# A change to a kernel

A Trainium2 kernel in raw Bass. Each change is traced through the code before it is run; then its result is given, and at the end why.

## The inputs

From the reference program:

~~~python
kernel_name = 'mk_adj_preln_d4_adj_r2_c59c73'
~~~

The reference program's inputs, by name, type and shape:

~~~text
x: float32 [64, 128, 128]
adj: int32 [64, 128, 128]
nodemask: float32 [64, 128]
L0_gnn_W: float32 [128, 128]
L0_gnn_b: float32 [128]
L0_gnn_a: float32 [256]
L1_gnn_W1: float32 [128, 128]
L1_gnn_b1: float32 [128]
L1_gnn_W2: float32 [128, 128]
L1_gnn_b2: float32 [128]
L1_gnn_Wu: float32 [128, 256]
L1_gnn_bu: float32 [128]
L2_gnn_W: float32 [128, 128]
L2_gnn_a_w: float32 [8, 256]
L2_gnn_a_b: float32 [8]
L3_gnn_W1: float32 [64, 128]
L3_gnn_b1: float32 [64]
L3_gnn_g1: float32 [64]
L3_gnn_be1: float32 [64]
L3_gnn_W2: float32 [1, 64]
L3_gnn_b2: float32 [1]
L3_gnn_Wg: float32 [128, 128]
L3_gnn_bg: float32 [128]
L3_gnn_gg: float32 [128]
L3_gnn_beg: float32 [128]
L3_gnn_Wt: float32 [128, 256]
L3_gnn_bt: float32 [128]
~~~

## The kernel

This version passes the check below. Parts that the changes do not touch are left out, as marked.

~~~python
from contextlib import ExitStack
import numpy as np
import concourse.bass as bass
from concourse import mybir
ALU = mybir.AluOpType
ACT = mybir.ActivationFunctionType
F32 = mybir.dt.float32
BF16 = mybir.dt.bfloat16
I32 = mybir.dt.int32
AX = mybir.AxisListType
B, N, C = 64, 128, 128
G = 4
QUADS = B // G
QC = G * N
# ... lines 15 to 23 left out
HID = C // 2
BIAS = 12
MAXED = (0, 2)
def done(n):
    return n + 1 + BIAS
def constants():
# ... lines 30 to 41 left out
    slab, half, step, node = np.meshgrid(MAXED, range(2), range(8), range(N), indexing="ij")
    other = (node + 1 + 8 * slab + 32 * half + step) % N
    ends = (np.arange(N)[:, None] == node.reshape(1, -1)) * 1.0 + (np.arange(N)[:, None] == other.reshape(1, -1))
# ... lines 45 to 57 left out
def build(nc, a, out):
    with ExitStack() as ctx:
        k = Parts()
        k.a = a
        k.sb = lambda c, name, shape, dt: c.enter_context(nc.sbuf_tensor(name, shape, dt))
        k.ps = lambda c, name, shape, dt=F32: c.enter_context(nc.psum_tensor(name, shape, dt))
        k.sem = lambda name: ctx.enter_context(nc.semaphore(name))
        sb = lambda name, shape, dt=F32: k.sb(ctx, name, shape, dt)
# ... lines 66 to 91 left out
        k.wgT = sb("l3_wgT", [C, C])
        k.wtT = sb("l3_wtT", [C, 2, C])
        k.bt = sb("l3_bt_bc", [N, C])
# ... lines 95 to 101 left out
def phase_load(nc, k, a):
    with ExitStack() as ctx:
# ... lines 104 to 112 left out
        ps = k.ps(ctx, "w_ps", [N, 8, 512])
        loaded, turned, copied, folded, spread = (k.sem(n) for n in (
            "w_loaded", "w_turned", "w_copied", "w_folded", "w_spread"))
        n_load = [0]
        DEPTH = 4
        ring = k.sb(ctx, "adj_ring", [N, DEPTH, QC], I32)
# ... lines 119 to 131 left out
        with nc.Block() as block:
            @block.sync
            def _(sp):
                def load(dst, src):
                    sp.dma_start(dst, src).then_inc(loaded, 16)
                    n_load[0] += 1
# ... lines 138 to 166 left out
            def _(act):
                for g in range(QUADS):
                    if g >= DEPTH:
                        act.wait_ge(masked, g - DEPTH + 1)
                        act.wait_ge(x_in[g % DEPTH], 16 * (g // DEPTH))
                    act.dma_start(ring[:, g % DEPTH, :].rearrange("n (b c) -> n b c", c=N),
                                  a["adj"][g * G:(g + 1) * G].rearrange("b n m -> n b m")).then_inc(adj_in[g % DEPTH], 16)
                    act.dma_start(k.x[:, g * QC:(g + 1) * QC].rearrange("n (b c) -> n b c", c=C),
                                  a["x"][g * G:(g + 1) * G].rearrange("b n c -> n b c")).then_inc(x_in[g % DEPTH], 16)
            @block.tensor
            def _(pe):
                pe.wait_ge(loaded, 16 * n_load[0])
                for i, (_, rows, _) in enumerate(turns):
                    last = nc.tensor.transpose(ps[:, i // 4, (i % 4) * N:(i % 4) * N + rows], raw[0:rows, i, :],
                                               k.ident[0:rows, 0:rows])
                for s in (0, 1):
                    nc.tensor.transpose(ps[:, 3, s * HEADS:(s + 1) * HEADS], a2raw[:, s * C:(s + 1) * C],
                                        k.ident[0:HEADS, 0:HEADS])
                nc.tensor.transpose(ps[:, 3, N:N + B], nmraw[:, :], k.ident[0:B, 0:B]).then_inc(turned, 1)
                pe.wait_ge(copied, 1)
                nc.tensor.matmul(ps[:, 4, 0:2], w0T[:, :], acol[:, :], start=True, stop=True)
                nc.tensor.matmul(ps[:, 5, 0:2 * HEADS], l2wT[:, :], aT[:].rearrange("c s h -> c (s h)"), start=True, stop=True)
                nc.tensor.matmul(ps[:, 6, 0:2], b0mat[:, :], acol[:, :], start=True, stop=True).then_inc(folded, 1)
# ... lines 190 to 224 left out
def phase_norm(nc, k, layer):
    with ExitStack() as ctx:
        sb = lambda name: k.sb(ctx, f"n{layer}_{name}", [N, B], F32)
        msum, mdif, squares, within, apart, ve, sd = (sb(n) for n in (
            "mean_sum", "mean_dif", "squares", "within", "apart", "var_eps", "std"))
        halves, parts, eps_added, rooted = k.norm_sems
        with nc.Block() as block:
            @block.vector
            def _(dve):
                mean = (k.stats[:, :, 1], k.stats[:, :, 4])
                summed = (k.stats[:, :, 2], k.stats[:, :, 5])
# ... lines 236 to 248 left out
            def _(act):
                act.wait_ge(eps_added, layer + 1)
                nc.scalar.activation(sd[:, :], ve[:, :], ACT.Sqrt).then_inc(rooted, 1)
# ... lines 252 to 262 left out
def phase_gat(nc, k):
    phase_norm(nc, k, 0)
    with ExitStack() as ctx:
        sb = lambda name, shape, dt=F32: k.sb(ctx, "g_" + name, shape, dt)
# ... lines 267 to 276 left out
        psT, psH, psE, psD, psO = (k.ps(ctx, "g_" + n, [N, QC]) for n in ("psT", "psH", "psE", "psD", "psO"))
        sem = lambda name: k.sem("g_" + name)
        transposed, relued, h_mm, h_ready, e_mm, e_copied, leaky, negmax, expd = (sem(n) for n in (
            "transposed", "relued", "h_mm", "h_ready", "e_mm", "e_copied", "leaky", "negmax", "expd"))
        ex_turned, exT_ready, recip, scaled, out_mm, added = (sem(n) for n in (
# ... lines 282 to 293 left out
        with nc.Block() as block:
            @block.gpsimd
            def _(pool):
                for s in (k.centered, k.normed):
                    pool.sem_inc(s, BIAS)
                def step(g, p):
                    pool.wait_ge(transposed, done(g - 2))
                    normalize(nc, k, pool, xn[:, p, :], 0, g)
                with pool.Fori(0, QUADS // 2) as t:
                    for u in (0, 1):
                        step(2 * t + u, u)
            @block.tensor
            def _(pe):
# ... lines 307 to 314 left out
                def slot(g, p, exists):
# ... lines 316 to 349 left out
            def _(act):
# ... lines 351 to 356 left out
                def slot(g, p, exists):
# ... lines 358 to 375 left out
            def _(dve):
                for s in (h_ready, leaky, negmax, exT_ready, recip, scaled, added):
                    dve.sem_inc(s, BIAS)
                def slot(g, p, exists):
# ... lines 380 to 397 left out
                    if exists(4):
# ... lines 399 to 401 left out
                        for i in range(G):
                            xs = k.x[:, bass.ds((m * G + i) * C, C)]
# ... lines 404 to 422 left out
def phase_maxpass(nc, k):
    phase_norm(nc, k, 1)
    with ExitStack() as ctx:
        sb = lambda name, shape, dt=F32: k.sb(ctx, "m_" + name, shape, dt)
# ... lines 427 to 435 left out
        both = sb("both", [C, QC])
# ... lines 437 to 440 left out
        psF, psTT, psC, psU = (k.ps(ctx, "m_" + n, [N, QC]) for n in ("psF", "psTT", "psC", "psU"))
        psS = k.ps(ctx, "m_psS", [N, 4, 512])
        sem = lambda name: k.sem("m_" + name)
# ... lines 444 to 447 left out
        selected, reduced, merged, summed, mT_ready, u_mm, added = (sem(n) for n in (
# ... lines 449 to 452 left out
        def quads(eng, quad):
            quad(0, 0, False, True)
            with eng.Fori(0, QUADS // 2 - 1) as t:
                for u in (0, 1):
                    quad(2 * t + (u + 1), 1 - u, True, True)
            quad(QUADS - 1, 1, True, False)
        with nc.Block() as block:
            @block.sync
            def _(sp):
                sp.dma_start(sel[:, :], k.a["c_sel"]).then_inc(consts, 16)
                sp.dma_start(nhot[:, :], k.a["c_nhot"]).then_inc(consts, 16)
                sp.wait_ge(consts, 32)
            @block.gpsimd
            def _(pool):
                def step(g, p):
                    pool.wait_ge(transposed, done(g - 2))
                    normalize(nc, k, pool, xn[:, p, :], 1, g)
                with pool.Fori(0, QUADS // 2) as t:
                    for u in (0, 1):
                        step(2 * t + u, u)
# ... lines 473 to 593 left out
            def _(dve):
# ... lines 595 to 631 left out
                def update(g):
                    dve.wait_ge(u_mm, done(g))
                    xs = k.x[:, bass.ds(g * QC, QC)]
# ... lines 635 to 680 left out
def phase_heads(nc, k):
    phase_norm(nc, k, 2)
    with ExitStack() as ctx:
        sb = lambda name, shape, dt=F32: k.sb(ctx, "a_" + name, shape, dt)
# ... lines 685 to 706 left out
        psF, psA, psO = (k.ps(ctx, "a_" + n, [N, QC]) for n in ("psF", "psA", "psO"))
        psE = k.ps(ctx, "a_psE", [N, 2, HC])
        sem = lambda name: k.sem("a_" + name)
        grounded, consts, cleared, transposed, relued, h_mm, h_ready, s_mm, s_split = (sem(n) for n in (
            "grounded", "consts", "cleared", "transposed", "relued", "h_mm", "h_ready", "s_mm", "s_split"))
        placed, e_mm, e_copied, leaky, negmax, expd = (sem(n) for n in (
            "placed", "e_mm", "e_copied", "leaky", "negmax", "expd"))
        recip, scaled, att_mm, att_ready, out_mm, added = (sem(n) for n in (
# ... lines 715 to 728 left out
        with nc.Block() as block:
# ... lines 730 to 747 left out
            def _(pool):
# ... lines 749 to 752 left out
                def slot(g, p, i, behind, ahead):
                    n = g * G + i
                    if behind(3):
                        at = (i - 3) % G
                        pool.wait_ge(recip, done(n - 3))
                        per_head = ex[:, at, :].rearrange("n (h j) -> n h j", j=N)
                        nc.gpsimd.tensor_tensor(per_head, per_head, rz[:, at, :].unsqueeze(2).broadcast_to([N, HEADS, N]),
                                                ALU.mult).then_inc(scaled, 1)
                    if i == 1 and ahead(2):
                        normal(g + 2, p)
# ... lines 763 to 766 left out
            def _(pe):
# ... lines 768 to 780 left out
                def hidden(g):
# ... lines 782 to 785 left out
                def slot(g, p, i, behind, ahead):
# ... lines 787 to 822 left out
            def _(act):
# ... lines 824 to 829 left out
                def hidden(g, p):
# ... lines 831 to 833 left out
                def slot(g, p, i, behind, ahead):
                    n = g * G + i
                    if behind(2):
# ... lines 837 to 841 left out
                        for h in range(HEADS):
                            last = nc.scalar.activation(ex[:, at, b(h)], eu[:, i % 2, b(h)], ACT.Exp,
                                                        bias=nmx[:, i % 2, h:h + 1], accum_out=zs[:, at, h:h + 1])
# ... lines 845 to 857 left out
            def _(dve):
# ... lines 859 to 880 left out
                def finish(g):
                    dve.wait_ge(out_mm, done(g * G + (G - 1)))
                    xs = k.x[:, bass.ds(g * QC, QC)]
# ... lines 884 to 886 left out
                def slot(g, p, i, behind, ahead):
# ... lines 888 to 900 left out
                    if behind(1):
                        m = n - 1
                        dve.wait_ge(e_copied, done(m))
                        nc.vector.scalar_tensor_tensor(out=eu[:, odd, :], in0=psE[:, odd, :], scalar=0.01, in1=eu[:, odd, :],
                                                       op0=ALU.mult, op1=ALU.add).then_inc(leaky, 1)
                        dve.wait_ge(leaky, done(m))
                        dve.wait_ge(expd, done(m - 2))
                        nc.vector.tensor_reduce(nmx[:, odd, :], eu[:, odd, :].rearrange("n (h j) -> n h j", j=N), AX.X, ALU.max,
                                                negate=True).then_inc(negmax, 1)
# ... lines 910 to 915 left out
DUP = N + HID
SLABS = 4
DS = 8
HALF = DS * N
SC = 2 * HALF
NMAX = len(MAXED)
TAIL = HALF - HID
def phase_pairs(nc, k, a, out):
    phase_norm(nc, k, 3)
    with ExitStack() as ctx:
        hd = k.sb(ctx, "hd", [C, B * DUP + N], F32)
        alpha = k.sb(ctx, "p_alpha", [N, 1], F32)
        beta = k.sb(ctx, "p_beta", [N, 1], F32)
        diag0 = k.sb(ctx, "p_diag0", [N, 2 * N], F32)
# ... lines 930 to 944 stand in the diff
        hT = k.sb(ctx, "i_hT", [C, 2, QC], F32)
        rest = k.sb(ctx, "i_rest", [N, 2, G * HID], F32)
        psT, psY = k.ps(ctx, "i_psT", [N, QC]), k.ps(ctx, "i_psY", [N, 2, QC])
        sem = lambda name: k.sem("i_" + name)
        consts, transposed, relued, copied, y_mm, high_ready, rest_ready, mid_ready, low_ready = (sem(n) for n in (
            "consts", "transposed", "relued", "copied", "y_mm", "high_ready", "rest_ready", "mid_ready", "low_ready"))
        b = lambda i: slice(i * N, (i + 1) * N)
        part = lambda g, t: split[:, bass.ds(g * (G * 3 * HID), G * 3 * HID)].rearrange("n (b t o) -> n b t o", b=G, t=3)[:, :, t, :]
        rows = lambda v: v.rearrange("n (b o) -> n b o", o=HID)
        def quads(eng, step):
            with eng.Fori(0, QUADS // 2) as t:
                for u in (0, 1):
                    step(2 * t + u, u)
        with nc.Block() as block:
            @block.sync
            def _(sp):
                sp.dma_start(ends[:, :], k.a["c_ends"]).then_inc(consts, 16)
                sp.wait_ge(consts, 16)
            @block.gpsimd
            def _(pool):
                def step(g, p):
                    pool.wait_ge(transposed, done(g - 2))
                    normalize(nc, k, pool, xn[:, p, :], 3, g)
                quads(pool, step)
            @block.tensor
            def _(pe):
                for s in (transposed, y_mm):
                    pe.sem_inc(s, BIAS)
                def step(g, p):
                    pe.wait_ge(k.normed, normalized(3, g))
                    pe.wait_ge(relued, done(g - 1))
                    for i in range(G):
                        last = nc.tensor.transpose(psT[:, b(i)], xn[:, p, b(i)], k.ident[:, :])
                    last.then_inc(transposed, 1)
                    pe.wait_ge(relued, done(g))
                    pe.wait_ge(high_ready, done(g - 2))
                    pe.wait_ge(rest_ready, done(g - 2))
                    for i in range(G):
                        last = nc.tensor.matmul(psY[:, p, i * HID:(i + 1) * HID], hT[:, p, b(i)], k.p1T[:, :], start=True, stop=True)
                    last.then_inc(y_mm, 1)
                quads(pe, step)
            @block.scalar
            def _(act):
                for s in (relued, high_ready):
                    act.sem_inc(s, BIAS)
                def step(g, p):
                    act.wait_ge(transposed, done(g))
                    act.wait_ge(y_mm, done(g - 2))
                    act.wait_ge(copied, done(g - 2))
                    nc.scalar.activation(hT[:, p, :], psT[:, :], ACT.Relu).then_inc(relued, 1)
                    act.wait_ge(y_mm, done(g))
                    nc.scalar.activation(part(g, 0), rows(psY[:, p, 0:G * HID]), ACT.Copy, scale=-1.0).then_inc(high_ready, 1)
                quads(act, step)
            @block.vector
            def _(dve):
                for s in (copied, rest_ready, mid_ready, low_ready):
                    dve.sem_inc(s, BIAS)
                nc.vector.tensor_scalar(p1T2[:, :], k.p1T[:, :], 2.0, None, ALU.mult)
                def step(g, p):
                    dve.wait_ge(relued, done(g))
                    src = hT[:, p, :].rearrange("c (b n) -> c b n", n=N)
                    dst = hd[:, bass.ds(g * (G * DUP), G * DUP)].rearrange("c (b n) -> c b n", n=DUP)
                    nc.vector.tensor_copy(dst[:, :, 0:N], src)
                    nc.vector.tensor_copy(dst[:, :, N:DUP], src[:, :, 0:HID]).then_inc(copied, 1)
                    dve.wait_ge(high_ready, done(g))
                    dve.wait_ge(low_ready, done(g - 2))
                    nc.vector.scalar_tensor_tensor(out=rows(rest[:, p, :]), in0=rows(psY[:, p, 0:G * HID]), scalar=-1.0, in1=part(g, 0),
                                                   op0=ALU.mult, op1=ALU.subtract).then_inc(rest_ready, 1)
                    dve.wait_ge(rest_ready, done(g))
                    nc.vector.tensor_copy(part(g, 1), rows(rest[:, p, :])).then_inc(mid_ready, 1)
                    dve.wait_ge(mid_ready, done(g))
                    nc.vector.tensor_tensor(part(g, 2), rows(rest[:, p, :]), part(g, 1), ALU.subtract).then_inc(low_ready, 1)
                quads(dve, step)
def windows(hd, n, s):
    one = hd[:, bass.ds(n * DUP, N)]
    far = hd[:, bass.ds(n * DUP + (1 + DS * s), N)]
# ... lines 1021 to 1030 stand in the diff
        hsq = sb("hsq", [N, B * SLABS])
        tot = sb("tot", [N, 2])
        fold = sb("fold", [N, N])
        ones = sb("ones", [N, N])
        none = sb("none", [N, HID], BF16)
        weights = sb("weights", [N, 3, 3 * HID], BF16)
# ... lines 1037 to 1041 left out
        sem = lambda name: k.sem("v_" + name)
        cleared, consts, sub_done, psub_done, vabs_done, max_done, one_ready, w_mm, evacuated, squared, totals, folded, algebra, rooted, own_mm = (sem(n) for n in (
            "cleared", "consts", "sub_done", "psub_done", "vabs_done", "max_done", "one_ready", "w_mm", "evacuated", "squared", "totals", "folded", "algebra", "rooted", "own_mm"))
        weighed = sem("weighed")
        stored = [sem(f"stored{s}") for s in range(SLABS)]
# ... lines 1047 to 1055 left out
        with nc.Block() as block:
            @block.sync
            def _(sp):
                sp.dma_start(fold[:, :], k.a["c_fold"]).then_inc(consts, 16)
                sp.wait_ge(consts, 16)
                for s in range(SLABS):
                    sp.sem_inc(stored[s], 16)
                for m in range(B * SLABS):
# ... lines 1064 to 1069 stand in the diff
            def _(pool):
                for s in (weighed, psub_done):
                    pool.sem_inc(s, BIAS)
                def step(n, u):
                    pool.wait_ge(w_mm, done(n * SLABS - (2 * SLABS + 3)))
                    nc.gpsimd.tensor_copy(weights[:, u % 3, :], split[:, bass.ds(n * (3 * HID), 3 * HID)]).then_inc(weighed, 1)
                    one, far = windows(hd, n, SLABS - 1)
                    pool.wait_ge(vabs_done, done(2 * n - 1))
                    pool.wait_ge(w_mm, done((n - 2) * SLABS + 3))
                    nc.gpsimd.tensor_tensor(D[:, home(u, SLABS - 1), :].rearrange("c (h d i) -> c h d i", h=2, i=N), one, far,
                                            ALU.subtract).then_inc(psub_done, 1)
                graphs(pool, step)
            @block.vector
            def _(dve):
                for s in (sub_done, vabs_done, max_done, one_ready):
                    dve.sem_inc(s, BIAS)
# ... lines 1086 to 1089 left out
                def ahead(n, u):
                    nc.vector.tensor_copy(psX[:, u % 2, :], hd[:, bass.ds(n * DUP, N)]).then_inc(one_ready, 1)
                def step(n, u):
                    own = psX[:, u % 2, :].unsqueeze(1).unsqueeze(1).broadcast_to([C, 2, DS, N])
                    def larger(s):
                        dve.wait_ge(w_mm, done((n - 1) * SLABS + s // 2))
                        nc.vector.tensor_tensor(slab(s), own, windows(hd, n, s)[1], ALU.max).then_inc(max_done, 1)
# ... lines 1097 to 1143 left out
            def _(act):
                for s in (evacuated, squared):
                    act.sem_inc(s, BIAS)
                def step(n, u):
                    for at, s in enumerate(ORDER):
                        m = n * SLABS + at
                        buf = (u + at) % 3
                        act.wait_ge(w_mm, done(m))
                        act.wait_ge(stored[s], 16 * n + 16)
                        nc.scalar.activation(hid[:, s, :], psW[:, buf, :], ACT.Identity,
                                             accum_out=hsum[:, bass.ds(m, 1)]).then_inc(evacuated, 1)
                        act.wait_ge(squared, done(m - 2))
                        nc.scalar.activation(junk[:, at % 2, :], psW[:, buf, :], ACT.Square,
                                             accum_out=hsq[:, bass.ds(m, 1)]).then_inc(squared, 1)
                graphs(act, step)
                act.wait_ge(algebra, 5)
                nc.scalar.activation(v[:, 5:6], v[:, 4:5], ACT.Sqrt).then_inc(rooted, 1)
            @block.tensor
            def _(pe):
# ... lines 1163 to 1165 left out
                def step(n, u):
                    pe.wait_ge(weighed, done(n))
                    for at, s in enumerate(ORDER):
# ... lines 1169 to 1185 left out
                        for c in (0, 512):
                            for half in (0, 1):
                                w = width(c, half)
                                last = nc.tensor.matmul(psW[half * HID:half * HID + HID, buf, c:c + w], product[:, :],
                                                        D[:, home(u, s), half * HALF + c:half * HALF + c + w], start=s not in MAXED, stop=True)
                        last.then_inc(w_mm, 1)
                graphs(pe, step)
                pe.wait_ge(totals, 1)
                for part in (0, 1):
                    last = nc.tensor.matmul(psS[:, part:part + 1], fold[:, :], tot[:, part:part + 1], start=True, stop=True)
# ... lines 1196 to 1206 stand in the diff
        negbeta = sb("negbeta", [N, 1])
        linrows = sb("linrows", [N, 1])
        rowbias = sb("rowbias", [N, 1])
# ... lines 1210 to 1216 stand in the diff
        rz = sb("rz", [N, 2])
        ex = sb("ex", [N, 2, N])
        dg = sb("dg", [N, 2, N])
        attT = sb("attT", [N, 2, N])
        hx = sb("hx", [C, 2, N])
        hg = sb("hg", [N, 2, C])
        psR = k.ps(ctx, "s_psR", [N, 2, 512])
        psT, psM, psA, psG = (k.ps(ctx, "s_" + n, [N, 512]) for n in ("psT", "psM", "psA", "psG"))
        sem = lambda name: k.sem("s_" + name)
        consts, cleared, set_up, unfolded, prefilled, arelu_done, vrelu_done, affine_done, leaky_done, p0_mm, p1_mm = (sem(n) for n in (
            "consts", "cleared", "set_up", "unfolded", "prefilled", "arelu_done", "vrelu_done", "affine_done", "leaky_done", "p0_mm", "p1_mm"))
        rows_ready, turned, rot_ready, fwd_ready, m_mm, negmax, expd = (sem(n) for n in (
            "rows_ready", "turned", "rot_ready", "fwd_ready", "m_mm", "negmax", "expd"))
# ... lines 1230 to 1236 stand in the diff
        def graphs(eng, step):
            def peeled(n):
                step(n, n % 2, n // 2, *(0 <= n - lag < B for lag in range(LAGS)))
            for n in range(8):
                peeled(n)
            with eng.Fori(0, (B - 8) // 2) as t:
                for u in (0, 1):
                    step(2 * t + (u + 8), u, t + 4, *(True for lag in range(LAGS)))
            for n in range(B, B + LAGS - 1):
                peeled(n)
        slot = lambda p, s: 2 * p + s // 2
        with nc.Block() as block:
# ... lines 1249 to 1269 stand in the diff
                        sp.wait_ge(p0_mm, done(n))
                        load(2 * n + 4)
                        sp.wait_ge(affine_done, done(2 * n + 1))
                        load(2 * n + 5)
            @block.gpsimd
            def _(pool):
                pool.dma_start(dmask[:, :], k.a["c_dmask"]).then_inc(consts, 16)
                pool.dma_start(linrows[:, :], k.a["c_linrows"]).then_inc(consts, 16)
                for p in range(4):
# ... lines 1279 to 1294 stand in the diff
                nc.vector.memset(dg[:].rearrange("r p c -> r (p c)"), 1.0)
                nc.vector.tensor_tensor(coef[:, 0:1], alpha[:, :], w2, ALU.mult)
                nc.vector.tensor_tensor(coef[:, 1:2], beta[:, :], w2, ALU.mult)
                nc.vector.tensor_scalar(negbeta[:, :], beta[:, :], -1.0, None, ALU.mult)
                nc.vector.memset(place[:].rearrange("r m c -> r (m c)"), 0.0).then_inc(cleared, 1)
                dve.wait_ge(cleared, 1)
                for m, share in ((0, 0.99), (1, 1.0)):
                    nc.vector.tensor_scalar(place[0:HID, m, m:m + 1], k.pcol[0:HID, 3:4], share, None, ALU.mult)
                    nc.vector.tensor_scalar(place[HID:N, m, 2 + m:3 + m], k.pcol[HID:N, 3:4], share, None, ALU.mult)
                nc.vector.tensor_scalar(linear[0:HID, 0:1], coef[0:HID, 0:1], 0.01, None, ALU.mult)
                nc.vector.tensor_scalar(linear[HID:N, 2:3], coef[HID:N, 0:1], 0.01, None, ALU.mult)
                nc.vector.tensor_scalar(dg[:, 0, :], dg[:, 0, :], coef[:, 1:2], None, ALU.mult).then_inc(set_up, 1)
                dve.wait_ge(consts, 32)
                dve.wait_ge(unfolded, 1)
                nc.vector.scalar_tensor_tensor(out=rowbias[:, :], in0=psA[:, 1:2], scalar=linrows[:, 0:1], in1=k.pcol[:, 4:5],
                                               op0=ALU.mult, op1=ALU.add).then_inc(set_up, 1)
# ... lines 1311 to 1317 stand in the diff
                    if zero:
                        dve.wait_ge(loaded[slot(p, 1)], 16 * t + 16)
                        dve.wait_ge(p0_mm, done(n - 1))
                        nc.vector.tensor_scalar(hid[:, 1, :], h[:, slot(p, 1), 1, :], alpha[:, 0:1], negbeta[:, 0:1],
                                                ALU.mult, ALU.max).then_inc(vrelu_done, 1)
                    if two:
                        m = n - 2
                        dve.wait_ge(turned, done(m))
                        if four:
                            dve.wait_ge(written[p], 16 * (t - 1))
                        nc.vector.tensor_tensor(
                            rot[:, p, :].rearrange("i (s q d) -> i s q d", s=4, q=4),
                            psT[:, :].rearrange("i (d q s) -> i s q d", d=4, q=4)[:, 0:4],
                            dmask[:, :].rearrange("i (s q d) -> i s q d", s=4, q=4), ALU.mult).then_inc(rot_ready, 1)
                    if six:
                        m = n - 6
                        dve.wait_ge(expd, done(m))
                        dve.wait_ge(dg_ready, done(m - 2))
                        nc.vector.reciprocal(rz[:, p:p + 1], zs[:, p:p + 1]).then_inc(recip, 1)
                        dve.wait_ge(recip, done(m))
                        dve.wait_ge(att_mm, done(m - 2))
                        nc.vector.tensor_scalar(dg[:, p, :], k.ident[:, :], rz[:, p:p + 1], None, ALU.mult).then_inc(dg_ready, 1)
                    if five:
                        m = n - 5
                        dve.wait_ge(m_mm, done(m))
                        dve.wait_ge(expd, done(m - 2))
                        nc.vector.tensor_reduce(nmx[:, q:q + 1], psM[:, 0:N], AX.X, ALU.max, negate=True).then_inc(negmax, 1)
                    if zero:
                        leaky(n, 2)
                    if seven:
                        m = n - 7
                        dve.wait_ge(y_ready, done(m))
                        nc.vector.bn_stats(ystats[:, bass.ds(m, 1), :], hy[:, bass.ds(m * C, C)]).then_inc(counted, 1)
                    if six:
                        m = n - 6
                        dve.wait_ge(att_mm, done(m))
                        dve.wait_ge(y_mm, done(m - 2))
                        nc.vector.tensor_copy(attT[:, p, :], psA[:, 0:N]).then_inc(att_ready, 1)
                    if zero:
# ... lines 1357 to 1365 stand in the diff
                for s in (arelu_done, affine_done, rows_ready, expd, hg_ready, y_ready):
                    act.sem_inc(s, BIAS)
# ... lines 1368 to 1374 stand in the diff
                    if zero:
                        act.wait_ge(loaded[slot(p, 0)], 16 * t + 16)
                        act.wait_ge(p0_mm, done(n - 1))
                        nc.scalar.activation(hid[:, 0, :], h[:, slot(p, 0), 0, :], ACT.Relu, bias=beta[:, 0:1],
                                             scale=alpha[:, 0:1]).then_inc(arelu_done, 1)
                    if one:
                        m = n - 1
                        act.wait_ge(p1_mm, done(m))
                        act.wait_ge(turned, done(m - 1))
                        nc.scalar.activation(rows[:, :], psR[:, q, :], ACT.Identity, bias=rowbias[:, 0:1]).then_inc(rows_ready, 1)
                    if zero:
                        act.wait_ge(loaded[slot(p, 2)], 16 * t + 16)
                        affine(n, p, 2)
                    if seven:
                        m = n - 7
                        act.wait_ge(y_mm, done(m))
                        nc.scalar.activation(hy[:, bass.ds(m * C, C)], psA[:, 128:256], ACT.Identity,
                                             bias=k.pcol[:, 5:6]).then_inc(y_ready, 1)
                    if zero:
                        affine(n, p, 3)
                    if five:
                        m = n - 5
                        act.wait_ge(hg_mm, done(m))
                        act.wait_ge(y_mm, done(m - 2))
                        nc.scalar.activation(hg[:, q, :], psG[:, 0:C], ACT.Copy).then_inc(hg_ready, 1)
                        act.wait_ge(negmax, done(m))
                        act.wait_ge(att_mm, done(m - 2))
                        act.wait_ge(recip, done(m - 2))
                        nc.scalar.activation(ex[:, q, :], psM[:, 0:N], ACT.Exp, bias=nmx[:, q:q + 1],
                                             accum_out=zs[:, q:q + 1]).then_inc(expd, 1)
                graphs(act, step)
            @block.tensor
            def _(pe):
                for s in (p0_mm, p1_mm, turned, m_mm, att_mm, hg_mm, y_mm):
                    pe.sem_inc(s, BIAS)
                pe.wait_ge(set_up, 1)
                nc.tensor.matmul(psA[:, 1:2], dg[0:HID, 0, :], dg[0:HID, 1, 0:1], start=True, stop=True).then_inc(unfolded, 1)
                pe.wait_ge(set_up, 2)
                def first(n, p):
                    pe.wait_ge(rows_ready, done(n - 2))
                    pe.wait_ge(arelu_done, done(n))
                    pe.wait_ge(vrelu_done, done(n))
                    for q in range(4):
                        nc.tensor.matmul(psR[32 * q:32 * q + 32, p, :], place[:, 0, :], hid[:, q // 2, (q % 2) * 512:(q % 2) * 512 + 512],
                                         start=True, stop=False)
                    for q in range(4):
                        last = nc.tensor.matmul(psR[32 * q:32 * q + 32, p, :], linear[:, :],
                                                h[:, slot(p, 0), q // 2, (q % 2) * 512:(q % 2) * 512 + 512], start=False, stop=False)
                    last.then_inc(p0_mm, 1)
                def second(m, p):
# ... lines 1425 to 1431 stand in the diff
                    if one:
                        second(n - 1, q)
                    if five:
                        m = n - 5
                        pe.wait_ge(fwd_ready, done(m))
                        pe.wait_ge(expd, done(m - 1))
                        nc.tensor.matmul(psM[:, 0:N], k.ident[:, :], fwd[:, q, :], start=True, stop=False)
                        nc.tensor.matmul(psM[:, 0:N], fwd[:, q, :], k.ident[:, :], start=False, stop=False)
# ... lines 1440 to 1447 stand in the diff
                        pe.wait_ge(expd, done(m))
                        pe.wait_ge(y_ready, done(m - 1))
                        nc.tensor.matmul(psA[:, 0:N], ex[:, p, :], dg[:, p, :], start=True, stop=True).then_inc(att_mm, 1)
                    if zero:
                        first(n, p)
                    if one:
                        m = n - 1
                        pe.wait_ge(rows_ready, done(m))
                        pe.wait_ge(rot_ready, done(m - 1))
                        for d in range(4):
                            last = nc.tensor.transpose(psT[:, d * N:(d + 1) * N], rows[:, d * N:(d + 1) * N], k.ident[:, :])
                        last.then_inc(turned, 1)
                    if six:
                        m = n - 6
                        pe.wait_ge(att_ready, done(m))
# ... lines 1463 to 1482 stand in the diff
                for u in (0, 1):
                    step(2 * t + u, u, t)
# ... lines 1485 to 1491 stand in the diff
                    at[0] += 1
                    ins.then_inc(algebra, 1)
                    dve.wait_ge(algebra, at[0])
                c = lambda i: v[:, i:i + 1]
                gg, beg = k.pcol[:, 6:7], k.pcol[:, 7:8]
                link(nc.vector.bn_aggr(mv[:, :], ystats[:].rearrange("c b s -> c (b s)")))
                link(nc.vector.tensor_scalar(c(0), mv[:, 1:2], EPS, None, ALU.add))
                dve.wait_ge(rooted, 1)
# ... lines 1500 to 1503 left out
                def relu(g, p):
                    dve.wait_ge(scaled, done(g))
                    nc.vector.scalar_tensor_tensor(out=yn[:, p, :], in0=yn[:, p, :], scalar=0.01, in1=yn[:, p, :],
                                                   op0=ALU.mult, op1=ALU.max).then_inc(leaky, 1)
                def step(g, p, t, next=True):
# ... lines 1509 to 1536 stand in the diff
                act.wait_ge(algebra, 2)
                nc.scalar.activation(v[:, 1:2], v[:, 0:1], ACT.Sqrt).then_inc(rooted, 1)
                act.wait_ge(algebra, 6)
                def step(g, p, t):
                    act.wait_ge(u_mm, done(g - 2))
                    nc.scalar.activation(yn[:, p, :], hy[:, bass.ds(g * QC, QC)], ACT.Identity, bias=v[:, 5:6],
                                         scale=v[:, 3:4]).then_inc(scaled, 1)
                quads(act, step)
            @block.tensor
# ... lines 1546 to 1569 stand in the diff
        'L3_gnn_bt']
def kernel(**inputs):
    import numpy as _np
    import concourse.bacc as _bacc
    from concourse import mybir as _mybir
# ... lines 1575 to 1585 left out
~~~

## The check

Each version is built for the chip and then run in the instruction-level simulator with its race detector on. The run must end, and the outputs must be finite and agree with the reference within bounds. A version can fail by a data race, a semaphore race, a deadlock, NaN or inf, wrong values, a read of memory that it has not written, or a refusal by the build. The simulator fills memory that was never written with NaN and refuses most reads of bytes that still belong to an earlier tile.

## Change 1, to the kernel above

~~~diff
--- before.py
+++ after.py
@@ -930,15 +930,17 @@
         ystats = k.sb(ctx, "y_stats", [C, B, 6], F32)
         scratch = nc.dram_tensor("pair_scores", (4, N * 2 * N), F32).ap()
         hidden = nc.dram_tensor("pair_hidden", (B * SLABS, N, HALF), F32).ap()
+        ring = k.sb(ctx, "pair_ring", [N, SLABS + 1, SC], F32)
+        loaded = [k.sem(f"s_loaded{i}") for i in range(4)]
         with ExitStack() as hctx:
             split = k.sb(hctx, "p_split", [N, B * 3 * HID], BF16)
             ends = k.sb(hctx, "p_ends", [N, NMAX * 2 * HALF], BF16)
             p1T2 = k.sb(hctx, "p_w1T2", [C, HID], F32)
             phase_pair_inputs(nc, k, hd, split, ends, p1T2)
-            phase_pair_hidden(nc, k, hd, split, ends, p1T2, hidden, alpha, beta, diag0)
+            phase_pair_hidden(nc, k, hd, split, ends, p1T2, ring, loaded, hidden, alpha, beta, diag0)
         hy = k.sb(ctx, "hy", [N, B * C], F32)
-        phase_pair_scores(nc, k, hd, hy, hidden, alpha, beta, diag0, scratch, ystats)
-        phase_output(nc, k, hd, hy, ystats, out)
+        phase_pair_scores(nc, k, hd, hy, ring, loaded, hidden, alpha, beta, diag0, scratch, ystats)
+        phase_output(nc, k, hy, ystats, out)
 def phase_pair_inputs(nc, k, hd, split, ends, p1T2):
     with ExitStack() as ctx:
         xn = k.sb(ctx, "i_xn", [N, 2, QC], F32)
@@ -1021,10 +1023,12 @@
     part = list(one.ap)[0]
     return (bass.AP(one.tensor, one.offset, [part, [0, 2], [0, DS], [1, N]]),
             bass.AP(far.tensor, far.offset, [part, [HID // 2, 2], [1, DS], [1, N]]))
-def phase_pair_hidden(nc, k, hd, split, ends, p1T2, hidden, alpha, beta, diag0):
+def load_products(sp, ring, loaded, hidden, j):
+    sp.dma_start(ring[:, j % 4, :].rearrange("p (m c) -> p m c", m=2),
+                 hidden[2 * j:2 * j + 2].rearrange("m p c -> p m c")).then_inc(loaded[j % 4], 16)
+def phase_pair_hidden(nc, k, hd, split, ends, p1T2, D, loaded, hidden, alpha, beta, diag0):
     with ExitStack() as ctx:
         sb = lambda name, shape, dt=F32: k.sb(ctx, "v_" + name, shape, dt)
-        D = sb("pairs", [C, SLABS + 1, SC])
         hid = sb("hid", [N, SLABS, HALF])
         junk = sb("junk", [N, 2, HALF], BF16)
         hsum = sb("hsum", [N, B * SLABS])
@@ -1064,6 +1068,11 @@
                     s = ORDER[m % SLABS]
                     sp.wait_ge(evacuated, done(m))
                     sp.dma_start(hidden[m // SLABS * SLABS + s], hid[:, s, :]).then_inc(stored[s], 16)
+                sp.wait_ge(w_mm, done(B * SLABS - 1))
+                for s in range(SLABS):
+                    sp.wait_ge(stored[s], 16 * B)
+                for j in range(4):
+                    load_products(sp, D, loaded, hidden, j)
                 for s in range(SLABS):
                     sp.wait_ge(stored[s], 16 * (B + 1))
             @block.gpsimd
@@ -1196,11 +1205,12 @@
                 last.then_inc(folded, 1)
                 pe.wait_ge(algebra, 13)
                 nc.tensor.matmul(psS[:, 4:5], spread[0:HID, :], ones[0:HID, 0:1], start=True, stop=True).then_inc(own_mm, 1)
-def phase_pair_scores(nc, k, hd, hy, hidden, alpha, beta, diag0, scratch, ystats):
+def phase_pair_scores(nc, k, hd, hy, ring, loaded, hidden, alpha, beta, diag0, scratch, ystats):
     with ExitStack() as ctx:
         sb = lambda name, shape, dt=F32: k.sb(ctx, "s_" + name, shape, dt)
-        h = sb("h", [N, 4, 2, HALF])
-        hid = sb("hid", [N, SLABS, HALF])
+        h = ring[:, 0:4, :].rearrange("p j (m c) -> p j m c", m=2)
+        hid = sb("hid", [N, 2, HALF])
+        affined = ring[:, 4, :].rearrange("p (s c) -> p s c", s=2)
         place = sb("place", [N, 2, 32])
         linear = sb("linear", [N, 32])
         coef = sb("coef", [N, 2])
@@ -1210,7 +1220,7 @@
         dmask = sb("dmask", [N, HID])
         rows = sb("rows", [N, 512])
         rot = sb("rot", [N, 2, HID])
-        wide = sb("wide", [N, 2, 2 * N])
+        wide = sb("wide", [N, 2, N])
         fwd = sb("fwd", [N, 2, N])
         nmx = sb("nmx", [N, 2])
         zs = sb("zs", [N, 2])
@@ -1230,7 +1240,7 @@
         recip, dg_ready, att_mm, att_ready, hg_mm, hg_ready, y_mm, y_ready, counted = (sem(n) for n in (
             "recip", "dg_ready", "att_mm", "att_ready", "hg_mm", "hg_ready", "y_mm", "y_ready", "counted"))
         hx_ready = sem("hx_ready")
-        loaded = [sem(f"loaded{i}") for i in range(4)]
+        xb_ready, x_added = sem("xb_ready"), sem("x_added")
         written = [sem("written0"), sem("written1")]
         back = [sem("back0"), sem("back1")]
         LAGS = 8
@@ -1249,21 +1259,23 @@
             @block.sync
             def _(sp):
                 def load(j):
-                    sp.dma_start(h[:, j % 4, :, :], hidden[2 * j:2 * j + 2].rearrange("m p c -> p m c")).then_inc(loaded[j % 4], 16)
+                    load_products(sp, ring, loaded, hidden, j)
                 def scatter(m):
                     sp.wait_ge(rot_ready, done(m))
                     dst = scratch[m % 4]
                     sp.dma_start(bass.AP(dst.tensor, dst.offset + 1, [[2 * N + 1, N], [1, HID]]), rot[:, m % 2, :]).then_inc(written[m % 2], 16)
                 def gather(m):
                     sp.wait_ge(written[m % 2], 16 * (m // 2 + 1))
+                    sp.wait_ge(m_mm, done(m - 2))
+                    src = scratch[m % 4].rearrange("(i j) -> i j", j=2 * N)
+                    sp.dma_start(fwd[0:HID, m % 2, :], src[0:HID, 0:N]).then_inc(back[m % 2], 16)
                     sp.wait_ge(fwd_ready, done(m - 2))
-                    sp.dma_start(wide[:, m % 2, :], scratch[m % 4].rearrange("(i j) -> i j", j=2 * N)).then_inc(back[m % 2], 16)
-                for j in range(4):
-                    load(j)
-                sp.wait_ge(prefilled, 64)
+                    sp.dma_start(wide[HID:N, m % 2, :], src[HID:N, HID:HID + N]).then_inc(back[m % 2], 16)
                 for n in range(B + 3):
                     if n >= 3:
                         gather(n - 3)
+                    if n == 2:
+                        sp.wait_ge(prefilled, 64)
                     if 2 <= n < B + 2:
                         scatter(n - 2)
                     if n + 2 < B:
@@ -1279,16 +1291,19 @@
                     pool.dma_start(scratch[p].rearrange("(i j) -> i j", j=2 * N), diag0[:, :]).then_inc(prefilled, 16)
                 pool.wait_ge(consts, 32)
                 pool.wait_ge(prefilled, 64)
-                pool.sem_inc(hx_ready, BIAS)
+                for s in (hx_ready, xb_ready):
+                    pool.sem_inc(s, BIAS)
                 def step(n, p, t, zero, one, two, three, four, five, six, seven):
                     if four:
                         m = n - 4
                         pool.wait_ge(hg_mm, done(m - 2))
                         nc.gpsimd.tensor_copy(hx[:, p, :], hd[:, bass.ds(m * DUP, N)]).then_inc(hx_ready, 1)
+                        xs = k.x[:, bass.ds(m * C, C)]
+                        nc.gpsimd.tensor_tensor(xs, xs, k.bt[:, :], ALU.add).then_inc(xb_ready, 1)
                 graphs(pool, step)
             @block.vector
             def _(dve):
-                for s in (vrelu_done, leaky_done, rot_ready, fwd_ready, negmax, recip, dg_ready, att_ready, counted):
+                for s in (vrelu_done, leaky_done, rot_ready, fwd_ready, negmax, recip, dg_ready, att_ready, counted, x_added):
                     dve.sem_inc(s, BIAS)
                 w2 = k.pcol[:, 3:4]
                 nc.vector.memset(linear[:, :], 0.0)
@@ -1311,7 +1326,7 @@
                 dve.wait_ge(set_up, 2)
                 def leaky(m, s):
                     dve.wait_ge(affine_done, done(2 * m + (s - 2)))
-                    nc.vector.scalar_tensor_tensor(out=hid[:, s, :], in0=hid[:, s, :], scalar=0.01, in1=hid[:, s, :],
+                    nc.vector.scalar_tensor_tensor(out=affined[:, s - 2, :], in0=affined[:, s - 2, :], scalar=0.01, in1=affined[:, s - 2, :],
                                                    op0=ALU.mult, op1=ALU.max).then_inc(leaky_done, 1)
                 def step(n, p, t, zero, one, two, three, four, five, six, seven):
                     q = 1 - p
@@ -1357,9 +1372,16 @@
                         leaky(n, 3)
                     if four:
                         m = n - 4
-                        dve.wait_ge(back[p], 16 * (t - 1))
+                        dve.wait_ge(back[p], 32 * (t - 1))
                         dve.wait_ge(m_mm, done(m - 2))
-                        nc.vector.tensor_tensor(fwd[:, p, :], wide[:, p, 0:N], wide[:, p, N:2 * N], ALU.add).then_inc(fwd_ready, 1)
+                        nc.vector.tensor_copy(fwd[HID:N, p, 0:HID], wide[HID:N, p, HID:N])
+                        nc.vector.tensor_copy(fwd[HID:N, p, HID:N], wide[HID:N, p, 0:HID]).then_inc(fwd_ready, 1)
+                    if five:
+                        m = n - 5
+                        dve.wait_ge(hg_mm, done(m))
+                        dve.wait_ge(xb_ready, done(m))
+                        xs = k.x[:, bass.ds(m * C, C)]
+                        nc.vector.tensor_tensor(xs, psG[:, C:2 * C], xs, ALU.add).then_inc(x_added, 1)
                 graphs(dve, step)
             @block.scalar
             def _(act):
@@ -1368,7 +1390,7 @@
                 act.wait_ge(set_up, 2)
                 def affine(n, p, s):
                     act.wait_ge(p1_mm, done(n - 1))
-                    nc.scalar.activation(hid[:, s, :], h[:, slot(p, s), s % 2, :], ACT.Identity, bias=beta[:, 0:1],
+                    nc.scalar.activation(affined[:, s - 2, :], h[:, slot(p, s), s % 2, :], ACT.Identity, bias=beta[:, 0:1],
                                          scale=alpha[:, 0:1]).then_inc(affine_done, 1)
                 def step(n, p, t, zero, one, two, three, four, five, six, seven):
                     q = 1 - p
@@ -1425,7 +1447,7 @@
                     pe.wait_ge(leaky_done, done(2 * m + 1))
                     for q in range(4):
                         last = nc.tensor.matmul(psR[32 * q:32 * q + 32, p, :], place[:, 1, :],
-                                                hid[:, 2 + q // 2, (q % 2) * 512:(q % 2) * 512 + 512], start=False, stop=True)
+                                                affined[:, q // 2, (q % 2) * 512:(q % 2) * 512 + 512], start=False, stop=True)
                     last.then_inc(p1_mm, 1)
                 def step(n, p, t, zero, one, two, three, four, five, six, seven):
                     q = 1 - p
@@ -1440,8 +1462,10 @@
                         nc.tensor.matmul(psM[:, 0:N], k.identb[:, :], k.negm[:, bass.ds(m * N, N)], start=False,
                                          stop=True).then_inc(m_mm, 1)
                         pe.wait_ge(hg_ready, done(m - 1))
+                        pe.wait_ge(x_added, done(m - 1))
                         pe.wait_ge(hx_ready, done(m))
-                        nc.tensor.matmul(psG[:, 0:C], hx[:, q, :], k.wgT[:, :], start=True, stop=True).then_inc(hg_mm, 1)
+                        nc.tensor.matmul(psG[:, 0:C], hx[:, q, :], k.wgT[:, :], start=True, stop=True)
+                        nc.tensor.matmul(psG[:, C:2 * C], hx[:, q, :], k.wtT[:, 0, :], start=True, stop=True).then_inc(hg_mm, 1)
                     if six:
                         m = n - 6
                         pe.wait_ge(dg_ready, done(m))
@@ -1463,20 +1487,16 @@
                         pe.wait_ge(hg_ready, done(m))
                         nc.tensor.matmul(psA[:, 128:256], hg[:, p, :], attT[:, p, :], start=True, stop=True).then_inc(y_mm, 1)
                 graphs(pe, step)
-def phase_output(nc, k, hd, hy, ystats, out):
+def phase_output(nc, k, hy, ystats, out):
     with ExitStack() as ctx:
         sb = lambda name, shape, dt=F32: k.sb(ctx, "o_" + name, shape, dt)
         mv = sb("mv", [C, 2])
         v = sb("v", [C, 6])
-        hq = sb("hq", [C, 2, QC])
         yn = sb("yn", [C, 2, QC])
-        t1 = sb("t1", [N, 2, QC])
-        res = sb("res", [N, 2, QC])
         psU = k.ps(ctx, "o_psU", [N, 2, 512])
         sem = lambda name: k.sem("o_" + name)
-        algebra, rooted, scaled, leaky, h_copied, u_mm, biased, res_ready = (sem(n) for n in (
-            "algebra", "rooted", "scaled", "leaky", "h_copied", "u_mm", "biased", "res_ready"))
-        stored = [sem("stored0"), sem("stored1")]
+        algebra, rooted, scaled, leaky, u_mm, summed, stored = (sem(n) for n in (
+            "algebra", "rooted", "scaled", "leaky", "u_mm", "summed", "stored"))
         b = lambda i: slice(i * N, (i + 1) * N)
         def quads(eng, step):
             with eng.Fori(0, QUADS // 2) as t:
@@ -1485,7 +1505,7 @@
         with nc.Block() as block:
             @block.vector
             def _(dve):
-                for s in (leaky, biased, res_ready):
+                for s in (leaky, summed):
                     dve.sem_inc(s, BIAS)
                 at = [0]
                 def link(ins):
@@ -1509,28 +1529,14 @@
                     if next:
                         relu(g + 1, 1 - p)
                     dve.wait_ge(u_mm, done(g))
-                    dve.wait_ge(res_ready, done(g - 2))
-                    nc.vector.tensor_tensor(
-                        t1[:, p, :].rearrange("n (b c) -> n b c", c=C), psU[:, p, :].rearrange("n (b c) -> n b c", c=C),
-                        k.bt[:, :].unsqueeze(1).broadcast_to([N, G, C]), ALU.add).then_inc(biased, 1)
-                    dve.wait_ge(biased, done(g))
-                    dve.wait_ge(stored[p], 16 * t + 16)
-                    nc.vector.tensor_tensor(res[:, p, :], t1[:, p, :], k.x[:, bass.ds(g * QC, QC)], ALU.add).then_inc(res_ready, 1)
+                    xs = k.x[:, bass.ds(g * QC, QC)]
+                    nc.vector.tensor_tensor(xs, psU[:, p, :], xs, ALU.add).then_inc(summed, 1)
                 relu(0, 0)
                 with dve.Fori(0, QUADS // 2 - 1) as t:
                     for u in (0, 1):
                         step(2 * t + u, u, t)
                 step(QUADS - 2, 0, QUADS // 2 - 1)
                 step(QUADS - 1, 1, QUADS // 2 - 1, next=False)
-            @block.gpsimd
-            def _(pool):
-                pool.sem_inc(h_copied, BIAS)
-                def step(g, p, t):
-                    pool.wait_ge(u_mm, done(g - 2))
-                    nc.gpsimd.tensor_copy(
-                        hq[:, p, :].rearrange("c (b n) -> c b n", n=N),
-                        hd[:, bass.ds(g * (G * DUP), G * DUP)].rearrange("c (b n) -> c b n", n=DUP)[:, :, 0:N]).then_inc(h_copied, 1)
-                quads(pool, step)
             @block.scalar
             def _(act):
                 act.sem_inc(scaled, BIAS)
@@ -1546,24 +1552,19 @@
             def _(pe):
                 pe.sem_inc(u_mm, BIAS)
                 def step(g, p, t):
-                    pe.wait_ge(h_copied, done(g))
                     pe.wait_ge(leaky, done(g))
-                    pe.wait_ge(biased, done(g - 2))
+                    pe.wait_ge(summed, done(g - 2))
                     for i in range(G):
-                        nc.tensor.matmul(psU[:, p, b(i)], hq[:, p, b(i)], k.wtT[:, 0, :], start=True, stop=False)
-                        last = nc.tensor.matmul(psU[:, p, b(i)], yn[:, p, b(i)], k.wtT[:, 1, :], start=False, stop=True)
+                        last = nc.tensor.matmul(psU[:, p, b(i)], yn[:, p, b(i)], k.wtT[:, 1, :], start=True, stop=True)
                     last.then_inc(u_mm, 1)
                 quads(pe, step)
             @block.sync
             def _(sp):
-                for p in (0, 1):
-                    sp.sem_inc(stored[p], 16)
                 for g in range(QUADS):
-                    sp.wait_ge(res_ready, done(g))
+                    sp.wait_ge(summed, done(g))
                     sp.dma_start(out[g * G:(g + 1) * G].rearrange("b n c -> n b c"),
-                                 res[:, g % 2, :].rearrange("n (b c) -> n b c", c=C)).then_inc(stored[g % 2], 16)
-                for p in (0, 1):
-                    sp.wait_ge(stored[p], 16 * (QUADS // 2) + 16)
+                                 k.x[:, g * QC:(g + 1) * QC].rearrange("n (b c) -> n b c", c=C)).then_inc(stored, 16)
+                sp.wait_ge(stored, 16 * QUADS)
 _INS = ['x', 'adj', 'nodemask', 'L0_gnn_W', 'L0_gnn_b', 'L0_gnn_a', 'L1_gnn_W1', 'L1_gnn_b1', 'L1_gnn_W2', 'L1_gnn_b2',
         'L1_gnn_Wu', 'L1_gnn_bu', 'L2_gnn_W', 'L2_gnn_a_w', 'L2_gnn_a_b', 'L3_gnn_W1', 'L3_gnn_b1', 'L3_gnn_g1',
         'L3_gnn_be1', 'L3_gnn_W2', 'L3_gnn_b2', 'L3_gnn_Wg', 'L3_gnn_bg', 'L3_gnn_gg', 'L3_gnn_beg', 'L3_gnn_Wt',
~~~

### Trace

1. The hunks.
- `phase_pairs`: new `ring` [N,5,2048] f32; `loaded` semaphores moved up.
- `load_products` added; `D` becomes `ring`.
- Hidden-phase sync: waits on `w_mm` and `stored`, then four loads into `ring`.
- Scores: `h` is ring slots 0 to 3, `affined` is slot 4, `hid` and `wide` shrink.
- New semaphores `xb_ready`, `x_added`.
- `gather` becomes two DMAs on `back`; the `prefilled` wait moves to `n == 2`.
- GpSimd adds `k.bt` into `k.x`.
- VectorE: `leaky` on `affined`, two copies into `fwd`, `psG[:, C:2 * C]` added into `k.x`.
- ScalarE: `affine` writes `affined`.
- TensorE: second matmul into `psG`, wait on `x_added`.
- `phase_output`: `hq`, `t1`, `res` and the GpSimd block go; the sum is done in `k.x`; one `stored`.

2. Early loads, source side. With j = 0 to 3, `hidden[2 * j:2 * j + 2]` covers rows 0 to 7, which are graphs 0 and 1. Each `stored[s]` starts at 16 by `sem_inc`, and graph n's store brings it to 16n+32. The wait `16 * B` = 1024 means the stores of graphs 0 to 62 have landed. Can two stores on one semaphore overlap? `act.wait_ge(stored[s], 16 * n + 16)` precedes the evacuation that releases store n, so only one is in flight. Rows 0 to 7 are therefore written before the loads.

3. Early loads, destination side. They overwrite ring slots 0 to 3, which served as `D`. `sp.wait_ge(w_mm, done(B * SLABS - 1))` is 268 = BIAS + 256, the last `w_mm` increment. The Trainium skill, TensorE: Matmul & The Clock Gate, states that matmuls complete in program order, so all TensorE reads of `D` are over. The GpSimd and VectorE writes of `D` feed those matmuls; the TensorE waits for them are left out and unchanged. Each `loaded[i]` reaches 16, which is what `16 * t + 16` asks at t = 0, and `load(2 * n + 4)` continues with j = 4 into slot 0 as before. `affined` in slot 4 is never a load target, since `j % 4` stays below 4, and it is written by `affine` before `leaky` reads it.

4. `prefilled`. `gather` first runs at n = 3 and `scatter` at n = 2, and the wait stands above `scatter(0)` in the same trip. All four prefills share the count and 64 is the total, so the move is harmless.

5. Values of the new gather. The scatter puts row i at flat offset 1 + 257i, that is columns i+1 to i+64 of a 256-wide row. For i < 64 the last column is at most 127, so `src[0:HID, 0:N]` holds everything. For i ≥ 64 the columns run 65 to 191, and `src[HID:N, HID:HID + N]` is columns 64 to 191. The copies place source columns 128 to 191 at `fwd` columns 0 to 63 and 64 to 127 at 64 to 127. The old add summed both halves; equality needs `diag0` to be zero off its diagonal, and its construction is left out. The diagonal entry (i, i) lies inside both new windows.

6. The count on `back`. Each gather adds 32 to `back[m % 2]`. For m = 0: n = 4, t = 2, wait 32. For m = 2: n = 6, t = 3, wait 64. For m = 63: n = 67, t = 33, wait 1024 = 32 gathers × 32. The totals agree.

7. Can a later gather fill the count of an earlier one? The Trainium skill, DMA: Bandwidth & Descriptors, warns that two DMAs in flight on one semaphore can meet a wait early. The first DMA of gather(m+2) is issued after `sp.wait_ge(m_mm, done(m))`. `m_mm(m)` follows `pe.wait_ge(fwd_ready, done(m))`, which follows `dve.wait_ge(back[p], ...)` for m. So nothing of gather(m+2) is issued until the wait for gather(m) has passed, and that wait needs the full 32 of both DMAs. The same `m_mm` wait protects `fwd[0:HID]` from being overwritten under the `psM` matmuls, and `fwd_ready` at done(m − 2) protects `wide`. `fwd_ready` sits on the second copy; the two copies write disjoint columns on one FIFO queue.

8. Is the new wait on `m_mm` part of a cycle? gather(m) is in sync trip m+3 and needs `m_mm(m-2)`, issued in TensorE step m+3 after `second(m+2)`. That needs `leaky_done` for graph m+2, whose loads were issued in sync trip m. It also needs `fwd_ready(m-2)`, from VectorE step m+2, which needs gather(m−2) in trip m+1 and loads of graph m+2. TensorE step m+2 ends with `turned`, needing ScalarE step m+2 only. All sync work needed lies in earlier trips, so the chain unwinds.

9. The bank `psG`. TensorE writes columns 0:128 and 128:256 of one 512-column bank. Both matmuls use `start=True, stop=True`; the second clears bits, not data, so the first result stays. The next write, m+1, waits on `hg_ready` and `x_added` at done(m), so TensorE is kept from both readers. `x_added(m-1)` comes at the end of VectorE step m+4, which needs only TensorE step m+4 and GpSimd step m+3; no cycle.

10. The two readers of `psG`. ScalarE, under `if five`:
`act.wait_ge(hg_mm, done(m))`, `act.wait_ge(y_mm, done(m - 2))`, then the Copy from `psG[:, 0:C]`.
VectorE, under `if five`:
`dve.wait_ge(hg_mm, done(m))`, `dve.wait_ge(xb_ready, done(m))`, then the add from `psG[:, C:2 * C]`.
Does anything order them? Take m = 0, n = 5. VectorE's last wait on ScalarE before the add is `affine_done` in `leaky(5, 3)`, and `affine(n, p, 3)` stands above the Copy in ScalarE's step, so it says nothing about the Copy. Its waits on `expd` reach at most m − 1, from ScalarE step m + 4. No VectorE line waits on `hg_ready`, and TensorE has waited only for `hg_ready(m-1)` before `hg_mm(m)`. In the other direction ScalarE never waits on `x_added`; its `negmax` wait comes after the Copy and refers to an earlier VectorE instruction. The same holds for m = 30 and m = 63. The Trainium skill, PSUM — Partial Sum Buffer, states that two engines on one bank and quadrant collide, reads against reads and disjoint columns included. Both reads span all 128 partitions of that bank, so this is an unordered bank access on every graph.

11. `k.x` in the scores phase. GpSimd adds `k.bt` to slice m, all in SBUF, and VectorE follows through `xb_ready` at done(m); slices differ per m. `k.x` rows are nodes and `psG[:, C:2 * C]` = `hx`ᵀ·`wtT[:, 0, :]` is node by channel, matching the removed `hq` matmul. The statistics were taken earlier. The biases of `xb_ready` and `x_added` are set by their own engines.

12. Output phase. `summed` at done(g − 2) replaces `biased` as guard of `psU[:, p, :]`. Four `start=True` matmuls write disjoint columns without accumulation. The store waits on `summed` at done(g), and the only wait on `stored` is the total 256. The removed `h_copied` and `stored[p]` waits guarded buffers that are gone. Each x slice ends as x + bt + h·Wt0 + yn·Wt1, the old sum.

13. Space. In the hidden phase `ring` replaces `D`; in the scores phase its 40 KiB replace 32 KiB of `h` and 8 KiB of `hid`. It is new in the inputs phase, which holds less than the hidden phase, and in the output phase, where 40 KiB arrive against 12 KiB freed, with only about 4 KiB of `yn` beside them.

14. Weighing. Counts, values, cycles and the early loads close on printed lines. The one open fault is step 10: ScalarE and VectorE read the bank of `psG` with no semaphore between them, from graph 0 on and on every schedule. The version is expected to fail with a data race in the form of a PSUM bank conflict; a pass remains possible only if the detector lets two readers share a bank.

Verdict before the run: it fails with a data race (chance of passing: 24 in 100).

### Result

The version failed with a data race.

~~~text
PsumBankConflict: PSUM bank conflict (core 0): DVE READ(s_psG) and the earlier Activation READ(s_psG) both use PSUM bank 5, partitions 0-31, and nothing orders them: the earlier instruction is Activation instruction #1629 and engine DVE is only synchronized with Activation instructions through #1628.
Prior Instruction I-9527 : ACT Activation wait:S[s_y_mm]>=11 out=[dt.float32@s_hg_set:[[256, 128], [1, 128]]] in=[dt.float32@s_psG_set:[[512, 128], [1, 128]], 0, 1, 0] func=ActivationFunctionType.Copy  update:S[s_hg_ready]++1
Current Instruction I-9113 : DVE TensorTensor wait:S[s_xb_ready]>=13 out=[dt.float32@x_all_set:[[8192, 128], [1, 128]]] in=[dt.float32@s_psG_set+128:[[512, 128], [1, 128]], dt.float32@x_all_set:[[8192, 128], [1, 128]]] op=AluOpType.add  update:S[s_x_added]++1
~~~

## Trying a fix

Step 10 found this fault. Bank 5 is `psG`: the earlier reader is Activation instruction #1629, the Copy that raises `s_hg_ready`. The DVE TensorTensor raising `s_x_added` waits on `s_xb_ready` >= 13, `done(0)`, and knows ScalarE only through #1628. It needs `hg_ready` at `done(m)`.

~~~diff
--- before.py
+++ after.py
@@ -1380,4 +1380,5 @@
                         m = n - 5
                         dve.wait_ge(hg_mm, done(m))
+                        dve.wait_ge(hg_ready, done(m))
                         dve.wait_ge(xb_ready, done(m))
                         xs = k.x[:, bass.ds(m * C, C)]
~~~

The Copy of graph m now completes before the VectorE add, and `x_added` already holds back the next `psG` matmuls, hence the next Copy. The new risk is a cycle: in step m + 5 the Copy needs TensorE work and earlier VectorE instructions, never this last add, so none is seen. `hg_ready` has its bias from ScalarE and reaches `done(63)`. Left-out lines and a fault hidden behind the first stop remain the main doubt. Chance of passing: 85 in 100.

The patched version passed the check.

The patched version passed in the simulator and was not run on a chip. It bears out that `dve.wait_ge(hg_ready, done(m))` closes the conflict and that the feared cycle does not arise in this check. The patch cures the fault: it gives up any overlap of the Copy with the add, and keeps the whole change. The forecast's doubt over left-out lines remains for the chip.

## Why change 1 failed

The rule is the one that step 10 takes from the page on PSUM: two engines may not access one bank and quadrant at once, reads against reads and disjoint columns included. By that page a chip raises `PSUM_COLLISION` and colliding readers mostly get wrong data when the reads overlap. Before the change, ScalarE's Copy was the only printed reader of `psG`, so the waits between it and TensorE were enough.

The trace in hindsight. Step 10 decided it. Step 8 is false in one sentence: the TensorE step ends with `y_mm`, after waits on `att_ready` and `hg_ready`, and `turned` also waits on `rot_ready`, which VectorE gives in its step of the same number. Its conclusion stands, since the sync work these need lies in earlier trips. The "only" in step 9 leaves out the waits that stand above the add in the VectorE step, such as `affine_done` and `back`. Neither bears on the fault. The doubt in step 14, whether two readers may share a bank, is settled by the message: the detector refuses it where nothing orders the two reads. Step 3 rested on left-out TensorE waits for `D`, step 5 on the unprinted construction of `diag0`, and step 13 on an estimate without a byte total. The failing version built, so space held. The patched version keeps the early loads and the gather as they were and passed, so steps 3 and 5 hold as far as the check can tell.

To carry over. When a change puts a second matmul result into spare columns of a PSUM bank and another engine reads it, check that a wait, or a chain of waits through another engine, orders the two readers wherever they touch the same quadrant of the bank; keeping TensorE away from each reader is not enough. Disjoint columns and read-only access do not make unordered sharing safe.
